# A change to a kernel

A Trainium2 kernel in raw Bass for eight cores. Each change is traced through the code before it is run; then its result is given, and at the end why.

## The inputs

From the reference program:

~~~python
kernel_name = 'mk_macaron_d1_jaxref_1024_153f2c'
def setup_inputs(seed: int = 0):
    np.random.seed(seed)
    _w = jnp.asarray
    def _L0_attn_setup():
        import jax, jax.numpy as jnp
        import numpy as np
        B, S, D = (4, 4096, 1024)
        C = 8.0
        key = jax.random.key(seed)
        k_x, k_wa, k_wx, k_ba, k_bx, k_lam = jax.random.split(key, 6)
        x = jax.random.normal(k_x, (B, S, D), dtype=jnp.float32)
        std = 1.0 / np.sqrt(D)
        Wa = jax.random.normal(k_wa, (D, D), dtype=jnp.float32) * std
        Wx = jax.random.normal(k_wx, (D, D), dtype=jnp.float32) * std
        ba = jax.random.normal(k_ba, (D,), dtype=jnp.float32) * 0.02
        bx = jax.random.normal(k_bx, (D,), dtype=jnp.float32) * 0.02
        u = jax.random.uniform(k_lam, (D,), dtype=jnp.float32, minval=0.9, maxval=0.999)
        Lam = -jnp.log(jnp.power(u, -1.0 / C) - 1.0)
        return {'x': x, 'Wa': Wa, 'Wx': Wx, 'ba': ba, 'bx': bx, 'Lam': Lam}
    _L0_attn_in = _L0_attn_setup()
    def _L0_ffn_setup():
        import jax, jax.numpy as jnp
        import numpy as np
        EPS = 1e-05
        def rmsnorm(x):
            return x * jax.lax.rsqrt(jnp.mean(x * x, axis=-1, keepdims=True) + EPS)
        def act_quant(x):
            scale = 127.0 / jnp.clip(jnp.max(jnp.abs(x), axis=-1, keepdims=True), 1e-05)
            q = jnp.clip(jnp.round(x * scale), -128.0, 127.0) / scale
            return x + jax.lax.stop_gradient(q - x)
        def weight_quant(w):
            scale = 1.0 / jnp.clip(jnp.mean(jnp.abs(w)), 1e-05)
            q = jnp.clip(jnp.round(w * scale), -1.0, 1.0) / scale
            return w + jax.lax.stop_gradient(q - w)
        def bitlinear(x, w, b):
            xq = act_quant(rmsnorm(x))
            wq = weight_quant(w)
            return jnp.einsum('bsd,fd->bsf', xq, wq) + b
        key = jax.random.key(seed)
        k0, k1, k2 = jax.random.split(key, 3)
        B, S, D, F = (2, 8192, 1024, 4096)
        x = jax.random.normal(k0, (B, S, D), dtype=jnp.float32)
        w1 = jax.random.normal(k1, (F, D), dtype=jnp.float32) * (1.0 / np.sqrt(D))
        b1 = jnp.zeros((F,), dtype=jnp.float32)
        w2 = jax.random.normal(k2, (D, F), dtype=jnp.float32) * (1.0 / np.sqrt(F))
        b2 = jnp.zeros((D,), dtype=jnp.float32)
        return {'x': x, 'w1': w1, 'b1': b1, 'w2': w2, 'b2': b2}
    _L0_ffn_in = _L0_ffn_setup()
    _d = {
        "L0_attn_x": _L0_attn_in["x"],
        "L0_attn_Wa": _L0_attn_in["Wa"],
        "L0_attn_Wx": _L0_attn_in["Wx"],
        "L0_attn_ba": _L0_attn_in["ba"],
        "L0_attn_bx": _L0_attn_in["bx"],
        "L0_attn_Lam": _L0_attn_in["Lam"],
        "L0_ffn_w1": _L0_ffn_in["w1"],
        "L0_ffn_b1": _L0_ffn_in["b1"],
        "L0_ffn_w2": _L0_ffn_in["w2"],
        "L0_ffn_b2": _L0_ffn_in["b2"],
    }
    _x0 = _d["L0_attn_x"]
    _d["L0_attn_x"] = jax.random.normal(jax.random.fold_in(jax.random.key(seed), 1), (16, 4096, 1024), dtype=_x0.dtype)
    del _x0
    return _d
~~~

## The kernel

This version passes the check below. Parts that the changes do not touch are left out, as marked.

~~~python
import numpy as np
import ml_dtypes
from contextlib import ExitStack
import concourse.bass as bass
import concourse.mybir as mybir
from concourse.bass_utils import run_bass_kernel_spmd
F32 = mybir.dt.float32
BF16 = mybir.dt.bfloat16
F16 = mybir.dt.float16
F8 = mybir.dt.float8e4
I8 = mybir.dt.int8
AF = mybir.ActivationFunctionType
ALU = mybir.AluOpType
AX = mybir.AxisListType
D = 1024
F = 4096
NCORES = 8
EPS = 1e-5
C_GRIF = 8.0
ENGINES = ("sync", "tensor", "vector", "scalar", "gpsimd")
class Sched:
    DONE = {"tensor": "sT", "vector": "sV", "scalar": "sS", "gpsimd": "sG"}
    def __init__(self, nc, semnames):
        self.nc = nc
        self.sems = {}
        self.count = {n: 0 for n in semnames}
        self.semnames = semnames
        self.q = {e: [] for e in ENGINES}
        self.entry = {}
    def make_sems(self, stack):
        for n in self.semnames:
            self.sems[n] = stack.enter_context(self.nc.semaphore(n))
    def fence(self, toks):
        self.entry = {e: list(toks) for e in ENGINES}
    def queue(self, eng, fn, sem, n, waits):
        waits = [w for w in list(waits) + self.entry.pop(eng, []) if w is not None]
        for s, v in waits:
            if v > self.count[s]:
                raise AssertionError(f"wait on future {s}: {v} > {self.count[s]}")
        self.q[eng].append((tuple(waits), fn, sem, n))
        self.count[sem] += n
        return (sem, self.count[sem])
    def put(self, eng, fn, waits=()):
        return self.queue(eng, fn, self.DONE[eng], 1, waits)
    def dma(self, sem, dst, src, waits=()):
        return self.queue("sync", lambda q: q.dma_start(dst, src), sem, 16, waits)
    def tok(self, sem):
        return (sem, self.count[sem])
    def flush(self, block):
# ... lines 50 to 53 left out
            def body(engine, ops=ops):
                passed = {}
                for waits, fn, sem, n in ops:
                    for s, v in waits:
                        if passed.get(s, 0) >= v:
                            continue
                        engine.wait_ge(self.sems[s], v)
                        passed[s] = v
                    fn(engine).then_inc(self.sems[sem], n)
            getattr(block, eng)(body)
        self.q = {e: [] for e in ENGINES}
def build_program(B_core=2, S_seq=4096):
    NTOK = B_core * S_seq
    GPERSEQ = S_seq // 128
    nc = bass.Bass("TRN2", target_bir_lowering=False)
    x_in = nc.dram_tensor("L0_attn_x", [B_core, S_seq, D], F32, kind="ExternalInput").ap()
    wa_in = nc.dram_tensor("L0_attn_Wa", [D, D], F32, kind="ExternalInput").ap()
    wx_in = nc.dram_tensor("L0_attn_Wx", [D, D], F32, kind="ExternalInput").ap()
    ba_in = nc.dram_tensor("L0_attn_ba", [D], F32, kind="ExternalInput").ap()
    bx_in = nc.dram_tensor("L0_attn_bx", [D], F32, kind="ExternalInput").ap()
    lam_in = nc.dram_tensor("L0_attn_Lam", [D], F32, kind="ExternalInput").ap()
    w1_in = nc.dram_tensor("L0_ffn_w1", [F, D], F32, kind="ExternalInput").ap()
    b1_in = nc.dram_tensor("L0_ffn_b1", [F], F32, kind="ExternalInput").ap()
    w2_in = nc.dram_tensor("L0_ffn_w2", [D, F], F32, kind="ExternalInput").ap()
    b2_in = nc.dram_tensor("L0_ffn_b2", [D], F32, kind="ExternalInput").ap()
    id_f_in = nc.dram_tensor("ident_f32", [128, 128], F32, kind="ExternalInput").ap()
    nc.dram_tensor("ident_f16", [128, 128], F16, kind="ExternalInput")
    id_b_in = nc.dram_tensor("ident_bf16", [128, 128], BF16, kind="ExternalInput").ap()
    y_out = nc.dram_tensor("y", [B_core, S_seq, D], F32, kind="ExternalOutput").ap()
    xs1 = nc.dram_tensor("xs1", [B_core, S_seq, D], F32, kind="Internal").ap()
    xs2 = nc.dram_tensor("xs2", [B_core, S_seq, D], F32, kind="Internal").ap()
    wg = nc.dram_tensor("wg", [8, 128, 2 * D], BF16, kind="Internal").ap()
    sch = Sched(nc, ["sC", "sW", "sLA", "sLB", "sOA", "sOB", "sGL", "sGO", "sWA", "sWB", "sWC",
                     "sT", "sV", "sS", "sG"]
                + [f"sR{i}" for i in range(34)] + [f"sH{i}" for i in range(6)])
    put, dma = sch.put, sch.dma
    def gtile(g):
        return g // GPERSEQ, (g % GPERSEQ) * 128
    with ExitStack() as top:
        sch.make_sems(top)
        sb = lambda name, shape, dt=F32: top.enter_context(nc.sbuf_tensor(name, shape, dt))
        w1T = sb("w1T", [128, 8 * F], F8)
        w2T = sb("w2T", [128, 32 * D], F8)
        ident_f = sb("ident_f", [128, 128])
        ident_b = sb("ident_b", [128, 128], BF16)
        nhalf = sb("nhalf", [128, 1])
        coef_h = sb("coef_h", [128, 8])
        ba_h = sb("ba_h", [128, 8])
        bx_h = sb("bx_h", [128, 8])
        carry = sb("carry", [128, 8])
        wM1 = sb("wM1", [128, 1])
        wM2h = sb("wM2h", [128, 1])
        sw1 = sb("sw1", [128, 1])
        sw2 = sb("sw2", [128, 1])
        def weights(early):
            NB = 26
            with ExitStack() as ph:
                psb = lambda n, shape, dt=F32: ph.enter_context(
                    nc.sbuf_tensor("p0" + n, shape, dt))
                ring = [psb(f"_ring{i}", [128, 1024]) for i in range(NB)]
                junk = psb("_junk", [128, 1024], BF16)
                t8 = [psb(f"_t8{i}", [128, 1024], I8) for i in range(4)]
                ones = psb("_ones", [128, 128])
                sums = psb("_sums", [128, 64])
                tot = psb("_tot", [128, 4])
                vec8 = [psb(f"_vec{i}", [8, 128]) for i in range(3)]
                pq = [ph.enter_context(nc.psum_tensor(f"p0_q{i}", [128, 1024], BF16))
                      for i in range(4)]
                pc = ph.enter_context(nc.psum_tensor("p0_c", [128, 512], F32))
                buf = [r[:] for r in ring]
                buf += [w2T[:, i * 4096:(i + 1) * 4096].bitcast(F32) for i in range(8)]
                put("vector", lambda v: v.memset(nhalf[:], -0.5))
                t_ones = put("vector", lambda v: v.memset(ones[:], 1.0))
                slot_free = [None] * len(buf)
                slot_load = [None] * len(buf)
                issued = [0]
                st = {}
                def load_to(i, src):
                    slot_load[i] = dma(f"sR{i}", buf[i], src, [slot_free[i], slot_load[i]])
                    return i, slot_load[i]
                def fetch(src):
                    i = issued[0] % NB
                    issued[0] += 1
                    return load_to(i, src) + (issued[0],)
                def abs_sum(i, ld, n):
                    if n % 2 == 0:
                        t = put("scalar", lambda s: s.activation(
                            junk[:], buf[i], AF.Abs, accum_out=sums[:, n:n + 1]),
                            waits=[ld, st.get("junk")])
                        st["junk"] = t
                    else:
                        t = put("vector", lambda v: v.tensor_reduce(
                            sums[:, n:n + 1], buf[i], axis=AX.X, op=ALU.add,
                            apply_absolute_value=True), waits=[ld])
                    slot_free[i] = t
                    st["sum" + t[0]] = t
                def mean(n0, sw, wm, deq, c):
                    a = put("vector", lambda v: v.reduce_sum(
                        tot[:, c:c + 1], sums[:, n0:n0 + 32], axis=AX.X),
                        waits=[st["sumsS"], st["sumsV"]])
                    a = put("tensor", lambda t: t.matmul(
                        pc[:, c:c + 1], ones[:], tot[:, c:c + 1], start=True, stop=True),
                        waits=[a, t_ones])
                    a = put("vector", lambda v: v.tensor_scalar(
                        tot[:, c + 2:c + 3], pc[:, c:c + 1], 1.0 / (F * D), EPS,
                        op0=ALU.mult, op1=ALU.max), waits=[a])
                    st["pc"] = a
                    t_s = put("vector", lambda v: v.reciprocal(sw[:], tot[:, c + 2:c + 3]),
                              waits=[a])
                    put("vector", lambda v: v.tensor_single_scalar(
                        wm[:], tot[:, c + 2:c + 3], deq, op=ALU.mult), waits=[a])
                    return t_s
                def ternary(i, ld, sw, t_s, n, dst, on_vector):
                    b = n % 4
                    t_q = put("vector", lambda v: v.tensor_single_scalar(
                        t8[b][:], buf[i], sw[:], op=ALU.mult),
                        waits=[ld, t_s, st.get("tmm%d" % b)])
                    slot_free[i] = t_q
                    words = t8[b][:].bitcast(BF16)
                    for k in range(4):
                        t_m = put("tensor", lambda t, k=k: t.transpose(
                            pq[b][:, k * 128:(k + 1) * 128],
                            words[:, k * 128:(k + 1) * 128], ident_b[:]),
                            waits=[t_q, t_c, st.get("tev%d" % b)] if k == 0 else [])
                    st["tmm%d" % b] = t_m
                    src = pq[b][:, 0:512].bitcast(I8).rearrange("p (k c i) -> p k i c", k=4, i=2)
                    out = dst.rearrange("p (k i) c -> p k i c", i=2)
                    if on_vector:
                        t_e = put("vector", lambda v: v.tensor_scalar(
                            out, src, 1.0, -1.0, op0=ALU.min, op1=ALU.max,
                            saturate=False), waits=[t_m])
                    else:
                        t_e = put("scalar", lambda s: s.activation(
                            out, src, AF.Sign, saturate=False), waits=[t_m])
                    st["tev%d" % b] = t_e
                w1r = w1T[:].rearrange("p (k f) -> p k f", k=8)
                w2r = w2T[:].rearrange("p (k d) -> p k d", k=32)
                def rows1(c):
                    return w1_in[c * 128:(c + 1) * 128, :]
                def rows2(c):
                    d, f = c // 4 * 128, c % 4 * 1024
                    return w2_in[d:d + 128, f:f + 1024]
                def dst1(c):
                    return w1r[:, :, c * 128:(c + 1) * 128]
                def dst2(c):
                    db, fq = c // 4, c % 4
                    return w2r[:, fq * 8:(fq + 1) * 8, db * 128:(db + 1) * 128]
                held = {}
                for c in range(32):
                    held[c] = load_to(NB + c, rows1(c)) if c < 8 else fetch(rows1(c))[:2]
                    abs_sum(*held[c], c)
                dma("sC", ident_f[:], id_f_in)
                dma("sC", ident_b[:], id_b_in)
                for i, vin in enumerate((lam_in, ba_in, bx_in)):
                    dma("sC", vec8[i][:], vin.rearrange("(c p) -> c p", p=128))
                t_c = sch.tok("sC")
                t_s1 = mean(0, sw1, wM1, 1.0 / 127.0, 0)
                n = 0
                held2 = {}
                for c in list(range(8, 32)) + list(range(8)):
                    ternary(*held[c], sw1, t_s1, n, dst1(c), n % 8 == 7)
                    held2[n] = fetch(rows2(n))
                    abs_sum(*held2[n][:2], 32 + n)
                    n += 1
                for i, (dst, mul) in enumerate(((coef_h, 1.0), (ba_h, 0.5), (bx_h, 0.5))):
                    t_v = put("tensor", lambda t, i=i: t.transpose(
                        pc[:, 8 + i * 8:16 + i * 8], vec8[i][:], ident_f[0:8, 0:8]),
                        waits=[t_c, st["pc"]])
                    t_v = put("vector", lambda v, i=i, dst=dst, mul=mul:
                              v.tensor_single_scalar(dst[:], pc[:, 8 + i * 8:16 + i * 8],
                                                     mul, op=ALU.mult), waits=[t_v])
                    st["pc"] = t_v
                    if i == 0:
                        t_l = t_v
                t_l = put("scalar", lambda s: s.activation(
                    coef_h[:], coef_h[:], AF.Exp, scale=-1.0), waits=[t_l])
                t_l = put("scalar", lambda s: s.activation(
                    coef_h[:], coef_h[:], AF.Ln, bias=1.0), waits=[t_l])
                put("vector", lambda v: v.tensor_single_scalar(
                    coef_h[:], coef_h[:], -0.5 * C_GRIF, op=ALU.mult), waits=[t_l])
                early()
                t_s2 = mean(32, sw2, wM2h, 0.5 / 127.0, 1)
                late = [c for c in range(32) if issued[0] - held2[c][2] < NB]
                again = [c for c in range(32) if c not in late]
                for c in late:
                    ternary(*held2[c][:2], sw2, t_s2, n, dst2(c), n % 3 == 2)
                    n += 1
                    if again:
                        e = again.pop(0)
                        held2[e] = fetch(rows2(e))
                        late.append(e)
            return [sch.tok(s) for s in ("sT", "sV", "sS")]
        def plan():
            n_tiles = NTOK // 128
            n1 = n3 = 0
            slots = []
            while n3 < n_tiles:
                i = len(slots)
                due = n1 < n_tiles and 1 + 3 * (n1 // 2) - (n1 % 2 == 0) <= i
                if not due and n3 < n_tiles and i >= 5 + 3 * (n3 // 2) + 6 and n3 < n1:
                    slots.append((3, n3))
                    n3 += 1
                elif n1 < n_tiles:
                    slots.append((1, n1))
                    n1 += 1
                else:
                    slots.append(None)
            return slots
        def stream_phase():
            NX = 4
            NW = 3
            TW = 256
            NG = NTOK // TW
            PERSEQ = S_seq // TW
            slots = plan()
            tiles = [s for s in slots if s is not None]
            tile_at = {}
            for j, s in enumerate(slots):
                if s is not None:
                    tile_at[j] = len(tile_at)
            with ExitStack() as ph:
                psb = lambda n, shape, dt=F32: ph.enter_context(nc.sbuf_tensor(n, shape, dt))
                b2c = psb("f_b2c", [128, D])
                xb = [psb(f"f_xb{i}", [128, D]) for i in range(NX)]
                xc = psb("f_xc", [128, D])
                q1 = psb("f_q1", [128, D], I8)
                q1T = [psb(f"f_q1T{i}", [128, D], F16) for i in range(2)]
                bnb = psb("f_bnb", [128, 12])
                cols = [psb(f"f_col{i}", [128, 32]) for i in range(3)]
                aux = [ph.enter_context(nc.psum_tensor(f"aux{i}", [128, 512], F32))
                       for i in range(2)]
                with nc.Block("stream") as blk:
                    T = [dict() for _ in tiles]
                    G = [dict() for _ in range(NG)]
# ... lines 288 to 293 left out
                    def tile(j):
                        return tile_at.get(j)
                    def before(n, k):
                        return T[n - k] if n >= k else {}
                    def next_aux():
                        i = aux_n[0] % 2
                        aux_n[0] += 1
                        return i
                    def col(n, i, w=1):
                        return cols[n % 3][:, i:i + w]
                    MEAN, VAR, MX1, S1, VV, KK, C1, GM, MX2, S2, SQ, MS, RS, C2 = (
                        0, 1, 2, 3, 4, 5, 6, 8, 12, 13, 14, 16, 17, 18)
                    def load(n):
                        kind, m = tiles[n]
                        waits = [before(n, NX).get("stored"), before(n, 2).get("load")]
                        if kind == 3:
                            waits.append(G[m // 2]["stored"])
                        b, r = gtile(m)
                        T[n]["load"] = dma("sLA" if n % 2 == 0 else "sLB", xb[n % NX][:],
                                           (x_in if kind == 1 else xs2)[b, r:r + 128, :], waits)
                    def stats(n):
                        tj = T[n]
                        x = xb[n % NX]
                        prev3 = before(n, 3)
                        put("vector", lambda v: v.bn_stats(bnb[:, 0:6], x[:, 0:512]),
                            waits=[tj["load"], before(n, 1).get("mv")])
                        a = put("vector", lambda v: v.bn_stats(bnb[:, 6:12], x[:, 512:1024]))
                        mv = put("vector", lambda v: v.bn_aggr(col(n, MEAN, 2), bnb[:]),
                                 waits=[a, prev3.get("out"), prev3.get("c2"), prev3.get("q2")])
                        tj["mv"] = mv
                        tj["xc"] = put("vector", lambda v: v.tensor_single_scalar(
                            xc[:], x[:], col(n, MEAN), op=ALU.subtract),
                            waits=[mv, before(n, 1).get("q1")])
                        tj["xb2"] = put("gpsimd", lambda g: g.tensor_tensor(
                            x[:], x[:], b2c[:], op=ALU.add), waits=tok_b2 + [tj["xc"]])
                    def quant1(n):
                        tj = T[n]
                        mx = put("vector", lambda v: v.reduce_max(
                            col(n, MX1), xc[:], axis=AX.X, apply_absolute_value=True),
                            waits=[tj["xc"]])
                        a = put("vector", lambda v: v.tensor_scalar(
                            col(n, S1), col(n, MX1), 1e-10, 1.0 / 127.0,
                            op0=ALU.max, op1=ALU.mult), waits=[mx])
                        s1 = put("vector", lambda v: v.reciprocal(col(n, S1), col(n, S1)),
                                 waits=[a])
                        tj["q1"] = put("scalar", lambda s: s.activation(
                            q1[:], xc[:], AF.Copy, scale=col(n, S1)),
                            waits=[s1, before(n, 1).get("t1")])
                        a = put("gpsimd", lambda g: g.tensor_scalar(
                            col(n, VV), col(n, VAR), 1.0 + EPS, EPS * EPS,
                            op0=ALU.mult, op1=ALU.add), waits=[tj["mv"]])
                        a = put("gpsimd", lambda g: g.tensor_tensor(
                            col(n, KK), col(n, VV), nhalf[:], op=ALU.pow), waits=[a])
                        a = put("gpsimd", lambda g: g.tensor_scalar(
                            col(n, C1), col(n, MX1), col(n, KK), EPS,
                            op0=ALU.mult, op1=ALU.max), waits=[a, mx])
                        tj["c1"] = put("gpsimd", lambda g: g.tensor_tensor(
                            col(n, C1), col(n, C1), wM1[:], op=ALU.mult), waits=[a])
                    def transp(src, blocks, dst, waits_pe, waits_act):
                        i = next_aux()
                        words = src.bitcast(BF16)
                        out = aux[i][:].bitcast(BF16)
                        for c in range(blocks):
                            a = put("tensor", lambda t, c=c: t.transpose(
                                out[:, c * 128:(c + 1) * 128],
                                words[:, c * 128:(c + 1) * 128], ident_b[:]),
                                waits=(waits_pe + aux_free[i]) if c == 0 else [])
                        pair = out[:, 0:blocks * 128].bitcast(I8).rearrange(
                            "p (c t i) -> p c i t", t=128, i=2)
# ... lines 363 to 367 left out
                    def t1(n):
                        T[n]["t1"], T[n]["q1T"] = transp(
                            q1[:], 4, q1T[n % 2][:], [T[n]["q1"]], [before(n, 2).get("mm1")])
                    def mm1(n, p):
                        tj = T[n]
                        i = p % 2
# ... lines 374 to 382 left out
                        tj["mm1"] = a
                    def evict1(n, p):
                        tj = T[n]
                        prev = before(n, 1)
                        i = p % 2
                        sl = slice(p * 1024, (p + 1) * 1024)
                        ev = put("vector", lambda v: v.scalar_tensor_tensor(
                            hg[:, sl], pm[i][:], col(n, C1), b1c[:, sl],
                            op0=ALU.mult, op1=ALU.add),
                            waits=[tj["mm1"], tj["c1"], prev.get("q2"), prev.get("sq"), tok_b1])
                        pm_free[i] = ev
                        tj["gelu%d" % p] = put("scalar", lambda s: s.activation(
                            hg[:, sl], hg[:, sl], AF.Gelu), waits=[ev])
                    def gmax(n, p):
                        sl = slice(p * 1024, (p + 1) * 1024)
                        T[n]["gm"] = put("vector", lambda v: v.reduce_max(
                            col(n, GM + p), hg[:, sl], axis=AX.X, apply_absolute_value=True),
                            waits=[T[n]["gelu%d" % p]])
                    def square(n, hf):
                        tj = T[n]
                        sl = slice(hf * 2048, (hf + 1) * 2048)
                        tj["sq"] = put("scalar", lambda s: s.activation(
                            sqj[:], hg[:, sl], AF.Square, accum_out=col(n, SQ + hf)),
                            waits=[tj["gelu%d" % (2 * hf + 1)], tj.get("sq"),
                                   before(n, 1).get("sq")])
                    def scale2(n):
                        tj = T[n]
                        mx = put("vector", lambda v: v.reduce_max(
                            col(n, MX2), col(n, GM, 4), axis=AX.X), waits=[tj["gm"]])
                        a = put("vector", lambda v: v.tensor_scalar(
                            col(n, S2), col(n, MX2), 1e-5 * EPS ** 0.5, 1.0 / 127.0,
                            op0=ALU.max, op1=ALU.mult), waits=[mx])
                        tj["s2"] = put("vector", lambda v: v.reciprocal(
                            col(n, S2), col(n, S2)), waits=[a])
                        tj["mx2"] = mx
                    def quant2(n, p):
                        sl = slice(p * 1024, (p + 1) * 1024)
                        T[n]["q2"] = put("vector", lambda v: v.tensor_single_scalar(
                            q2[:, sl], hg[:, sl], col(n, S2), op=ALU.mult),
                            waits=[T[n]["s2"], before(n, 1).get("t2")])
                    def scale2b(n):
                        tj = T[n]
                        a = put("gpsimd", lambda g: g.tensor_tensor(
                            col(n, MS), col(n, SQ), col(n, SQ + 1), op=ALU.add),
                            waits=[tj["sq"]])
                        a = put("gpsimd", lambda g: g.tensor_scalar(
                            col(n, MS), col(n, MS), 1.0 / F, EPS, op0=ALU.mult, op1=ALU.add),
# ... lines 430 to 432 left out
                        a = put("gpsimd", lambda g: g.tensor_scalar(
                            col(n, C2), col(n, MX2), col(n, RS), EPS,
                            op0=ALU.mult, op1=ALU.max), waits=[a, tj["mx2"]])
                        tj["c2"] = put("gpsimd", lambda g: g.tensor_tensor(
                            col(n, C2), col(n, C2), wM2h[:], op=ALU.mult), waits=[a])
                    def t2(n, g):
                        T[n]["t2"], T[n]["q2T%d" % g] = transp(
                            q2[:, g * 2048:(g + 1) * 2048], 8,
                            q2T[:, g * 2048:(g + 1) * 2048],
                            [T[n]["q2"]], [before(n, 1).get("mm2")])
# ... lines 443 to 469 left out
                            done1[m] = tj["stored"]
                    gate_prep = {}
                    def g_before(t):
                        return G[t - 1] if t >= 1 else gate_prep
                    def gate_fetch(u):
                        src, c = (wa_in, wx_in)[u // 8], u % 8
                        gate_prep["load%d" % u] = dma(
                            "sH%d" % (u % 6), raw[u % 6], src[c * 128:(c + 1) * 128, :],
                            [gate_prep.get("load%d" % (u - 6)), gate_prep.get("cast%d" % (u - 6))])
                    def gate_piece(u):
                        i = next_aux()
                        h = u % 2
                        a = put("vector", lambda v: v.tensor_copy(half16[h], raw[u % 6]),
                                waits=[gate_prep["load%d" % u], gate_prep.get("tr%d" % (u - 2))])
                        gate_prep["cast%d" % u] = a
                        out = aux[i][:].bitcast(BF16)
                        for k in range(8):
                            b = put("tensor", lambda t, k=k: t.transpose(
                                out[:, k * 128:(k + 1) * 128],
                                half16[h][:, k * 128:(k + 1) * 128], ident_b[:]),
                                waits=[a] + aux_free[i] if k == 0 else [])
                        gate_prep["tr%d" % u] = b
                        e = put("scalar", lambda s: s.copy(staged[h], out),
                                waits=[b, gate_prep.get("wg%d" % (u - 2))])
                        aux_free[i] = [e]
                        gate_prep["wg%d" % u] = dma(
                            "sWA" if h == 0 else "sWB",
                            wg[u % 8, :, u // 8 * D:(u // 8 + 1) * D], staged[h],
                            [e, gate_prep.get("wg%d" % (u - 2))])
                        gate_prep["scan0"] = gate_prep["scan1"] = a
                        gate_prep["gates"] = b
                        if u + 6 < 16:
                            gate_fetch(u + 6)
                    def g_rows(ap, t):
                        b, r = gtile(2 * t)
                        return ap[b, r:r + TW, :].rearrange("(m p) d -> p m d", p=128)
                    def g_load(t):
                        waits = [done1[2 * t], done1[2 * t + 1], g_before(t).get("load")]
                        if t >= 2:
                            waits.append(G[t - 2]["stored"])
                        G[t]["load"] = dma("sGL", xg[t % 2][:].rearrange("p (m d) -> p m d", m=2),
                                           g_rows(xs1, t), waits)
                    wg_load = [None] * NW
                    wg_free = [None] * NW
                    def g_weights(t, c):
                        i = (8 * t + c) % NW
                        wg_load[i] = dma(("sWA", "sWB", "sWC")[i], gw[i][:], wg[c],
                                         [wg_free[i], wg_load[i], gate_prep["wg14"],
                                          gate_prep["wg15"]])
                    def g_stats(t, m):
# ... lines 520 to 522 left out
                        put("vector", lambda v: v.bn_stats(gbn[:, o:o + 6], x[:, 0:512]),
                            waits=[G[t]["load"], g_before(t).get("mv%d" % m)])
                        a = put("vector", lambda v: v.bn_stats(gbn[:, o + 6:o + 12],
                                                               x[:, 512:1024]))
# ... lines 527 to 533 left out
                    def g_norm(t, m):
                        x = xg[t % 2][:, m * D:(m + 1) * D]
                        cl = gcol[m]
                        last = G[t].get("tin0") if m == 1 else g_before(t).get("tin1")
                        G[t]["xn%d" % m] = put("vector", lambda v: v.tensor_scalar(
                            xn[:], x, cl[:, 0:1], cl[:, 3:4],
                            op0=ALU.subtract, op1=ALU.mult),
                            waits=[G[t]["rs%d" % m], last])
                    def g_tr_in(t, m, h):
                        i = next_aux()
                        for c in range(4):
                            k = h * 4 + c
                            a = put("tensor", lambda q, c=c, k=k: q.transpose(
                                aux[i][:, c * 128:(c + 1) * 128],
                                xn[:, k * 128:(k + 1) * 128], ident_f[:]),
                                waits=[G[t]["xn%d" % m]] + aux_free[i] if c == 0 else [])
                        G[t]["tin%d" % m] = a
                        src = aux[i][:].rearrange("p (k w) -> p k w", k=4)
# ... lines 552 to 588 left out
                    def half(h):
                        return slice(h * 4 * TW, (h + 1) * 4 * TW)
                    def g_decay(t, h):
                        for c in range(4 * h, 4 * h + 4):
                            sl = slice(c * TW, (c + 1) * TW)
                            a = put("scalar", lambda s, sl=sl, c=c: s.activation(
                                ar[:, sl], ar[:, sl], AF.Exp, scale=coef_h[:, c:c + 1],
                                bias=coef_h[:, c:c + 1]), waits=[G[t]["bi%d" % h]])
                        G[t]["a%d" % h] = a
                    def g_root(t, h):
                        last = G[t].get("b0") if h == 1 else g_before(t).get("b1")
                        a = put("scalar", lambda s: s.activation(
                            sq[:], ar[:, half(h)], AF.Square),
                            waits=[G[t]["a%d" % h], last, gate_prep["wg14"], gate_prep["wg15"]])
                        G[t]["s%d" % h] = put("scalar", lambda s: s.activation(
                            sq[:], sq[:], AF.Sqrt, scale=-0.25, bias=0.25), waits=[a])
                    def g_gated(t, h):
                        G[t]["p%d" % h] = put("vector", lambda v: v.scalar_tensor_tensor(
                            bi[:, half(h)], bi[:, half(h)], 1.0, xnT[:, half(h)],
                            op0=ALU.add, op1=ALU.mult),
                            waits=[G[t]["bi%d" % h], G[t]["xnT%d" % h]])
# ... lines 610 to 626 left out
                    def g_tr_out(t, m, h):
                        i = next_aux()
                        for c in range(4):
                            o = (h * 4 + c) * TW + m * 128
                            a = put("tensor", lambda q, c=c, o=o: q.transpose(
                                aux[i][:, c * 128:(c + 1) * 128],
                                xnT[:, o:o + 128], ident_f[:]),
                                waits=[G[t]["scan%d" % h]] + aux_free[i] if c == 0 else [])
                        G[t]["tout%d" % h] = a
                        o = m * D + h * 512
                        x = xg[t % 2]
                        e = put("vector", lambda v: v.tensor_tensor(
                            x[:, o:o + 512], aux[i][:], x[:, o:o + 512], op=ALU.add),
                            waits=[a, G[t]["xn%d" % m]])
                        aux_free[i] = [e]
                        G[t]["added"] = e
                    def g_store(t):
                        G[t]["stored"] = dma("sGO", g_rows(xs2, t),
                                             xg[t % 2][:].rearrange("p (m d) -> p m d", m=2),
                                             [G[t]["added"], g_before(t).get("stored")])
                    def recur(j, at):
                        if j < 4 and at >= 0:
                            gate_piece(4 * j + at)
                        if j == 4 and at == 0:
                            for c in range(NW):
                                g_weights(0, c)
                        if j < 2:
                            return
                        t, stage = (j - 5) // 3, (j - 5) % 3
                        live = 0 <= t < NG
                        if stage == 0:
                            if at == -1 and 1 <= t <= NG:
                                g_tr_out(t - 1, 0, 1)
                                g_tr_out(t - 1, 1, 1)
                                g_store(t - 1)
                            if live and at == 0:
                                g_tr_in(t, 0, 0)
                            if live and at == 1:
                                g_tr_in(t, 0, 1)
                                g_norm(t, 1)
                            if live and at == 2:
                                g_tr_in(t, 1, 0)
                            if live and at == 3:
                                g_tr_in(t, 1, 1)
                            if at == 3 and t + 1 < NG:
                                g_load(t + 1)
                        elif stage == 1:
                            if live and at >= 0:
                                for c in ((0, 1, 2), (3, 4, 5), (6, 7), ())[at]:
                                    g_gate(t, c)
                            if live and at == 1:
                                g_gated(t, 0)
                                g_decay(t, 0)
                                g_root(t, 0)
                            if at in (0, 1) and t + 1 < NG:
                                g_stats(t + 1, at)
                            if at == 2 and t + 1 < NG:
                                g_norm(t + 1, 0)
                            if live and at == 2:
                                g_scan(t, 0)
                        elif live:
                            if at == -1:
                                g_decay(t, 1)
                                g_gated(t, 1)
                            if at == 0:
                                g_root(t, 1)
                            if at == 1:
                                g_scan(t, 1)
                            if at == 2:
                                g_tr_out(t, 0, 0)
                                g_tr_out(t, 1, 0)
                    def ahead(j):
                        if tile(j) is not None:
                            load(tile(j))
                    def early():
                        ahead(0)
                        ahead(1)
                        dma("sC", b2c[:], bass.AP(b2_in.tensor, 0, [[0, 128], [1, D]]))
                        tok_b2.append(put("gpsimd", lambda g: g.tensor_single_scalar(
                            b2c[:], b2c[:], 0.5, op=ALU.mult), waits=[sch.tok("sC")]))
                        stats(0)
                        quant1(0)
                        t1(0)
                    sch.fence(weights(early))
                    b1c = psb("f_b1c", [128, F])
                    hg = psb("f_h", [128, F])
                    sqj = psb("f_sqj", [128, 2048], BF16)
                    q2 = psb("f_q2", [128, F], I8)
                    q2T = psb("f_q2T", [128, F], F16)
                    xg = [psb(f"g_xg{i}", [128, 2 * D]) for i in range(2)]
                    xn = psb("g_xn", [128, D])
                    xnT = psb("g_xnT", [128, 8 * TW])
                    xnB = psb("g_xnB", [128, 8 * TW], BF16)
                    ar = psb("g_ar", [128, 8 * TW])
# ... lines 721 to 724 left out
                    gcol = [psb(f"g_col{i}", [128, 8]) for i in range(2)]
                    pm = [ph.enter_context(nc.psum_tensor(f"f_pm{i}", [128, 1024], F32))
                          for i in range(2)]
                    po = ph.enter_context(nc.psum_tensor("f_po", [128, 1024], F32))
                    xnT_r = xnT[:].rearrange("p (k w) -> p k w", k=8)
                    xnB_r = xnB[:].rearrange("p (k w) -> p k w", k=8)
                    raw = [r[:, i * D:(i + 1) * D] for r in (xnT, ar, bi) for i in range(2)]
                    half16 = [xnB[:, i * D:(i + 1) * D] for i in range(2)]
                    staged = [sq[:].bitcast(BF16)[:, i * D:(i + 1) * D] for i in range(2)]
                    dma("sC", b1c[:], bass.AP(b1_in.tensor, 0, [[0, 128], [1, F]]))
                    tok_b1 = sch.tok("sC")
                    for u in range(len(raw)):
                        gate_fetch(u)
                    for j in range(len(slots) + 1):
                        cur, nxt, pre = tile(j), tile(j + 1), tile(j - 1)
                        ahead(j + 2)
                        if cur is not None:
                            mm1(cur, 0)
                            evict1(cur, 0)
                        if nxt is not None:
# ... lines 745 to 790 left out
        with nc.Block("fin") as blk:
            @blk.sync
            def _(q):
                for s in ("sOA", "sOB", "sGO"):
                    q.wait_ge(sch.sems[s], sch.count[s])
                q.nop()
    return nc
_NC_CACHE = {}
def _get_nc(B_core, S_seq):
    key = (B_core, S_seq)
    if key not in _NC_CACHE:
        _NC_CACHE[key] = build_program(B_core, S_seq)
    return _NC_CACHE[key]
def kernel(L0_attn_x, L0_attn_Wa, L0_attn_Wx, L0_attn_ba, L0_attn_bx, L0_attn_Lam,
           L0_ffn_w1, L0_ffn_b1, L0_ffn_w2, L0_ffn_b2):
    x = np.ascontiguousarray(np.asarray(L0_attn_x, dtype=np.float32))
    B, S, _ = x.shape
# ... lines 808 to 832 left out
~~~

## The check

Each version is built for the chip and then run in the instruction-level simulator with its race detector on. The run must end, and the outputs must be finite and agree with the reference within bounds. A version can fail by a data race, a semaphore race, a deadlock, NaN or inf, wrong values, a read of memory that it has not written, or a refusal by the build. The simulator fills memory that was never written with NaN and refuses most reads of bytes that still belong to an earlier tile.

## Change 1, to the kernel above

~~~diff
--- before.py
+++ after.py
@@ -85,7 +85,7 @@
     wg = nc.dram_tensor("wg", [8, 128, 2 * D], BF16, kind="Internal").ap()
     sch = Sched(nc, ["sC", "sW", "sLA", "sLB", "sOA", "sOB", "sGL", "sGO", "sWA", "sWB", "sWC",
                      "sT", "sV", "sS", "sG"]
-                + [f"sR{i}" for i in range(34)] + [f"sH{i}" for i in range(6)])
+                + [f"sR{i}" for i in range(32)] + [f"sH{i}" for i in range(6)])
     put, dma = sch.put, sch.dma
     def gtile(g):
         return g // GPERSEQ, (g % GPERSEQ) * 128
@@ -105,8 +105,9 @@
         wM2h = sb("wM2h", [128, 1])
         sw1 = sb("sw1", [128, 1])
         sw2 = sb("sw2", [128, 1])
-        def weights(early):
-            NB = 26
+        def weights(spare, begin, early):
+            NB = 22
+            LAG = 6
             with ExitStack() as ph:
                 psb = lambda n, shape, dt=F32: ph.enter_context(
                     nc.sbuf_tensor("p0" + n, shape, dt))
@@ -122,6 +123,7 @@
                 pc = ph.enter_context(nc.psum_tensor("p0_c", [128, 512], F32))
                 buf = [r[:] for r in ring]
                 buf += [w2T[:, i * 4096:(i + 1) * 4096].bitcast(F32) for i in range(8)]
+                buf += spare
                 put("vector", lambda v: v.memset(nhalf[:], -0.5))
                 t_ones = put("vector", lambda v: v.memset(ones[:], 1.0))
                 slot_free = [None] * len(buf)
@@ -163,7 +165,7 @@
                     put("vector", lambda v: v.tensor_single_scalar(
                         wm[:], tot[:, c + 2:c + 3], deq, op=ALU.mult), waits=[a])
                     return t_s
-                def ternary(i, ld, sw, t_s, n, dst, on_vector):
+                def rounded(i, ld, sw, t_s, n):
                     b = n % 4
                     t_q = put("vector", lambda v: v.tensor_single_scalar(
                         t8[b][:], buf[i], sw[:], op=ALU.mult),
@@ -176,15 +178,17 @@
                             words[:, k * 128:(k + 1) * 128], ident_b[:]),
                             waits=[t_q, t_c, st.get("tev%d" % b)] if k == 0 else [])
                     st["tmm%d" % b] = t_m
+                def clipped(n, dst, on_vector):
+                    b = n % 4
                     src = pq[b][:, 0:512].bitcast(I8).rearrange("p (k c i) -> p k i c", k=4, i=2)
                     out = dst.rearrange("p (k i) c -> p k i c", i=2)
                     if on_vector:
                         t_e = put("vector", lambda v: v.tensor_scalar(
                             out, src, 1.0, -1.0, op0=ALU.min, op1=ALU.max,
-                            saturate=False), waits=[t_m])
+                            saturate=False), waits=[st["tmm%d" % b]])
                     else:
                         t_e = put("scalar", lambda s: s.activation(
-                            out, src, AF.Sign, saturate=False), waits=[t_m])
+                            out, src, AF.Sign, saturate=False), waits=[st["tmm%d" % b]])
                     st["tev%d" % b] = t_e
                 w1r = w1T[:].rearrange("p (k f) -> p k f", k=8)
                 w2r = w2T[:].rearrange("p (k d) -> p k d", k=32)
@@ -200,7 +204,7 @@
                     return w2r[:, fq * 8:(fq + 1) * 8, db * 128:(db + 1) * 128]
                 held = {}
                 for c in range(32):
-                    held[c] = load_to(NB + c, rows1(c)) if c < 8 else fetch(rows1(c))[:2]
+                    held[c] = load_to(NB + c, rows1(c)) if c < 10 else fetch(rows1(c))[:2]
                     abs_sum(*held[c], c)
                 dma("sC", ident_f[:], id_f_in)
                 dma("sC", ident_b[:], id_b_in)
@@ -208,13 +212,18 @@
                     dma("sC", vec8[i][:], vin.rearrange("(c p) -> c p", p=128))
                 t_c = sch.tok("sC")
                 t_s1 = mean(0, sw1, wM1, 1.0 / 127.0, 0)
-                n = 0
                 held2 = {}
-                for c in list(range(8, 32)) + list(range(8)):
-                    ternary(*held[c], sw1, t_s1, n, dst1(c), n % 8 == 7)
-                    held2[n] = fetch(rows2(n))
-                    abs_sum(*held2[n][:2], 32 + n)
-                    n += 1
+                order1 = list(range(10, 32)) + list(range(10))
+                for n in range(32 + LAG):
+                    if n < 32:
+                        rounded(*held[order1[n]], sw1, t_s1, n)
+                        held2[n] = fetch(rows2(n))
+                    if n == 2:
+                        begin()
+                    if 2 <= n < 34:
+                        clipped(n - 2, dst1(order1[n - 2]), n % 8 == 7)
+                    if n >= LAG:
+                        abs_sum(*held2[n - LAG][:2], 32 + n - LAG)
                 for i, (dst, mul) in enumerate(((coef_h, 1.0), (ba_h, 0.5), (bx_h, 0.5))):
                     t_v = put("tensor", lambda t, i=i: t.transpose(
                         pc[:, 8 + i * 8:16 + i * 8], vec8[i][:], ident_f[0:8, 0:8]),
@@ -233,15 +242,16 @@
                     coef_h[:], coef_h[:], -0.5 * C_GRIF, op=ALU.mult), waits=[t_l])
                 early()
                 t_s2 = mean(32, sw2, wM2h, 0.5 / 127.0, 1)
-                late = [c for c in range(32) if issued[0] - held2[c][2] < NB]
-                again = [c for c in range(32) if c not in late]
-                for c in late:
-                    ternary(*held2[c][:2], sw2, t_s2, n, dst2(c), n % 3 == 2)
-                    n += 1
-                    if again:
-                        e = again.pop(0)
-                        held2[e] = fetch(rows2(e))
-                        late.append(e)
+                order2 = [c for c in range(32) if issued[0] - held2[c][2] < NB]
+                again = [c for c in range(32) if c not in order2]
+                order2 += again
+                for n in range(32 + 2):
+                    if n < 32:
+                        rounded(*held2[order2[n]][:2], sw2, t_s2, 32 + n)
+                    if n >= 2:
+                        clipped(30 + n, dst2(order2[n - 2]), n % 4 == 3)
+                    if n < len(again):
+                        held2[again[n]] = fetch(rows2(again[n]))
             return [sch.tok(s) for s in ("sT", "sV", "sS")]
         def plan():
             n_tiles = NTOK // 128
@@ -273,6 +283,7 @@
                     tile_at[j] = len(tile_at)
             with ExitStack() as ph:
                 psb = lambda n, shape, dt=F32: ph.enter_context(nc.sbuf_tensor(n, shape, dt))
+                b1c = psb("f_b1c", [128, F])
                 b2c = psb("f_b2c", [128, D])
                 xb = [psb(f"f_xb{i}", [128, D]) for i in range(NX)]
                 xc = psb("f_xc", [128, D])
@@ -389,7 +400,7 @@
                         ev = put("vector", lambda v: v.scalar_tensor_tensor(
                             hg[:, sl], pm[i][:], col(n, C1), b1c[:, sl],
                             op0=ALU.mult, op1=ALU.add),
-                            waits=[tj["mm1"], tj["c1"], prev.get("q2"), prev.get("sq"), tok_b1])
+                            waits=[tj["mm1"], tj["c1"], prev.get("q2"), prev.get("sq")] + tok_b2)
                         pm_free[i] = ev
                         tj["gelu%d" % p] = put("scalar", lambda s: s.activation(
                             hg[:, sl], hg[:, sl], AF.Gelu), waits=[ev])
@@ -476,12 +487,16 @@
                         gate_prep["load%d" % u] = dma(
                             "sH%d" % (u % 6), raw[u % 6], src[c * 128:(c + 1) * 128, :],
                             [gate_prep.get("load%d" % (u - 6)), gate_prep.get("cast%d" % (u - 6))])
+                    def gate_cast(u):
+                        if u < 16:
+                            gate_prep["cast%d" % u] = put("vector", lambda v: v.tensor_copy(
+                                half16[u % 2], raw[u % 6]),
+                                waits=[gate_prep["load%d" % u], gate_prep.get("tr%d" % (u - 2))])
                     def gate_piece(u):
+                        gate_cast(u + 1)
                         i = next_aux()
                         h = u % 2
-                        a = put("vector", lambda v: v.tensor_copy(half16[h], raw[u % 6]),
-                                waits=[gate_prep["load%d" % u], gate_prep.get("tr%d" % (u - 2))])
-                        gate_prep["cast%d" % u] = a
+                        a = gate_prep["cast%d" % u]
                         out = aux[i][:].bitcast(BF16)
                         for k in range(8):
                             b = put("tensor", lambda t, k=k: t.transpose(
@@ -645,9 +660,11 @@
                                              xg[t % 2][:].rearrange("p (m d) -> p m d", m=2),
                                              [G[t]["added"], g_before(t).get("stored")])
                     def recur(j, at):
-                        if j < 4 and at >= 0:
-                            gate_piece(4 * j + at)
-                        if j == 4 and at == 0:
+                        if j == 1 and at == -1:
+                            gate_cast(0)
+                        if 1 <= j < 5 and at >= 0:
+                            gate_piece(4 * (j - 1) + at)
+                        if j == 5 and at == 0:
                             for c in range(NW):
                                 g_weights(0, c)
                         if j < 2:
@@ -698,17 +715,18 @@
                     def ahead(j):
                         if tile(j) is not None:
                             load(tile(j))
-                    def early():
+                    def begin():
                         ahead(0)
                         ahead(1)
+                        dma("sC", b1c[:], bass.AP(b1_in.tensor, 0, [[0, 128], [1, F]]))
                         dma("sC", b2c[:], bass.AP(b2_in.tensor, 0, [[0, 128], [1, D]]))
+                    def early():
                         tok_b2.append(put("gpsimd", lambda g: g.tensor_single_scalar(
                             b2c[:], b2c[:], 0.5, op=ALU.mult), waits=[sch.tok("sC")]))
                         stats(0)
                         quant1(0)
                         t1(0)
-                    sch.fence(weights(early))
-                    b1c = psb("f_b1c", [128, F])
+                    sch.fence(weights([xb[2][:], xb[3][:]], begin, early))
                     hg = psb("f_h", [128, F])
                     sqj = psb("f_sqj", [128, 2048], BF16)
                     q2 = psb("f_q2", [128, F], I8)
@@ -731,8 +749,6 @@
                     raw = [r[:, i * D:(i + 1) * D] for r in (xnT, ar, bi) for i in range(2)]
                     half16 = [xnB[:, i * D:(i + 1) * D] for i in range(2)]
                     staged = [sq[:].bitcast(BF16)[:, i * D:(i + 1) * D] for i in range(2)]
-                    dma("sC", b1c[:], bass.AP(b1_in.tensor, 0, [[0, 128], [1, F]]))
-                    tok_b1 = sch.tok("sC")
                     for u in range(len(raw)):
                         gate_fetch(u)
                     for j in range(len(slots) + 1):
~~~

### Trace

1. The diff, in order.
 - sR semaphores go from 34 to 32.
 - `weights` takes `spare, begin, early`; NB goes 26 to 22; LAG = 6 is new.
 - `buf += spare` appends xb[2] and xb[3].
 - `ternary` splits into `rounded` (t8, pq, PE) and `clipped` (pq to w1T/w2T), with the clip two trips later.
 - The first pass parks 10 chunks outside the ring; abs_sum of w2 lags by 6; `begin()` runs at n == 2.
 - The second w2 pass becomes a fixed `order2` loop.
 - b1c is allocated before `weights`; its DMA moves into `begin`; `tok_b1` becomes `tok_b2`.
 - The gate cast (half16, raw) is separated and issued one piece ahead; gate pieces move to j = 1..4, the first `g_weights` to j = 5.
 - Left out, and not guessed at, among others: part of flush, transp, mm1, mm2, outp, g_gate, g_scan, g_stats, g_tr_in and the body of the main loop.

2. Slot count. buf is 22 ring + 8 w2T pieces + 2 spare = 32, so `sR{i}` runs 0..31, which matches range(32). `load_to(NB + c)` for c = 0..9 takes slots 22..31; c = 10..31 take 22 fetches, slots 0..21.

3. First pass slots. order1 = 10..31, 0..9. At n = 0, `rounded` reads slot 0 and sets slot_free[0] = t_q; fetch number 22 goes to slot 0 and waits for it. At n = 21 the slot is 21. At n = 22 `rounded` reads slot 22 (w2T), while fetch number 44 goes to slot 0, which holds held2[0]. Is held2[0] summed by then? abs_sum(held2[0]) is queued at n = 6 and sets slot_free[0], so the load waits for it. At n = 31 the fetch goes to slot 9, whose sum was queued at n = 15. The last sums come at n = 37, index 63; the second `mean` waits for both sumsS and sumsV. Closed.

4. The t8 and pq banks. `clipped(n - 2)` reads `st["tmm%d" % b]` with b = (n-2)%4. At loop trip 5, rounded(5) has set tmm1 and clipped(3) reads tmm3, set at trip 3. The next overwrite of tmm3 is trip 7. PE at trip 7 waits tev3, set by clipped(3) at trip 5. t_q at trip 7 waits tmm3. In the second loop the indices are 32+n and 30+n, so the residues continue: rounded(32) waits tev0 of clipped(28). Vector-side clips take index n-2 with n%8 == 7, for example index 5; PE needs t_q5, queued before it on Vector, and tev1, from clipped(1) at trip 3. No cycle. pq tiles are one 2 KiB bank each, and each engine handover carries a token, so the PSUM bank rule of the Trainium skill holds.

5. Second pass. issued = 54, held2[c][2] = 23 + c, and 54 - 23 - c < 22 gives c = 10..31. These sit in slots 10..21 and 0..9. again = 0..9. At n = 0 rounded reads held2[10] in slot 10, then fetch 54 goes to 54%22 = 10 and waits that t_q. At n = 9 the slot is 19. held2[0] is consumed at n = 22, long after its fetch. All 32 dst2 are written by n = 33.

6. w2T as a buffer against w2T as a result. Its pieces are last read by t_q at trips 22..29. The second pass's clips wait on PE transposes that wait a t_q of index 32 or more, later on Vector and behind t_s2. Closed.

7. The spare buffers. xb[2], xb[3] are read by t_q at trips 30 and 31. `begin` calls only `ahead(0)` and `ahead(1)`, which fill xb[0], xb[1]. load(2) comes from `ahead(j + 2)` after the fence; the first sync entry after the fence (a `gate_fetch`) waits on sT, sV, sS. Closed.

8. Space. Ring loses 4 × 4096 = 16384 bytes per partition in the weight phase; b1c adds F × 4 = 16384. Peak there is equal, and the later phase holds the same tensors. The raw, half16 and hg memory that reuses the ring is behind the fence.

9. b1c's wait. Both b1c and b2c DMAs use sC: 5 × 16 = 80, then 96, 112. `early` takes `sch.tok("sC")` = 112 on gpsimd, whose token is in tok_b2. evict1 waits `+ tok_b2`, so both transfers have landed. tok_b2 is a list, as `waits=tok_b2 + [tj["xc"]]` shows; `early` fills it before evict1 is queued.

10. Can b1c's increments meet PE's wait sC >= 80? Sync issues b1c after fetch 2, which waits t_q of trips 0..2; those t_q have no tmm wait. So no token puts b1c after PE's `t_c` wait. The Trainium skill says two DMAs in flight on one semaphore can fill each other's count. This is a real weakness on paper. In time, the five small DMAs were issued before `mean` was reached, PE meets t_c right after t_q0, and b1c is issued behind t_q2, so the count is then 80 from the right five. The earlier version also has gpsimd's wait at 96 beside b1c, issued behind a fence without sG, and it passes; that is no proof for PE's wait. The point stays open as a small risk.

11. Gate prep. cast(0) at j = 1, at = -1; piece u calls gate_cast(u+1), waiting load(u+1) and tr(u-1). Trip u = 0: load1 exists from the initial six, tr(-1) is None. u = 5: load6 was fetched in piece 0. u = 14: cast 15 waits load15 (piece 9) and tr13. u = 15: gate_cast(16) does nothing. gate_fetch(u+6) waits cast(u), which already exists. half16[(u+1)%2] was last read by tr(u-1). Closed; the call with at = -1 at j = 1 is in unseen lines, though stages 0 and 2 rely on the same value.

12. Moved stages. Pieces end at j = 4, at = 3. g_load(0) at j = 2 and g_stats/g_norm at j = 3 write xg, gbn, gcol, xn, none of them gate buffers. The first xnT write is g_tr_in(0, …) at j = 5, after piece 15, with scan0/scan1 = cast15 and gates = tr15 as before. g_root waits wg14 and wg15 for sq. g_weights(0, …) at j = 5 finds wg14/wg15 set, and the first g_gate is at j = 6.

13. Weighing. Slot rotation, clip lag, spare buffers and gate shift all close. The riskiest new access is the load of xb[2] over a weight chunk, closed by `sch.fence(weights(...))`. The one open matter is sC's wait at 80 beside the earlier b1c DMA; if anything fails it is a semaphore race there. The forecast is a pass.

Verdict before the run: it passes the check (chance of passing: 77 in 100).

### Result

The version failed with a semaphore race.

~~~text
SemaphoreRace: SP (I-93) increments semaphore 100:sC from 80 to 96 and is not ordered after PE (I-1852)'s wait for it >= 80, which can be met by SP (I-77) (incremented it to 16), SP (I-78) (incremented it to 32), SP (I-79) (incremented it to 48), SP (I-80) (incremented it to 64), SP (I-81) (incremented it to 80) and also by SP (I-78) (incremented it to 32), SP (I-79) (incremented it to 48), SP (I-80) (incremented it to 64), SP (I-81) (incremented it to 80) and this update: on hardware the wait may pass after either.
~~~

## Trying a fix

Step 10 of the trace found this. I-77 to I-81 are the five small loads, I-93 is b1c's load in `begin` taking sC from 80 to 96, and I-1852 is PE's `t_c` wait; b2c's load repeats the slip. Both need their own semaphore.

~~~diff
--- before.py
+++ after.py
@@ -84,5 +84,5 @@
     xs2 = nc.dram_tensor("xs2", [B_core, S_seq, D], F32, kind="Internal").ap()
     wg = nc.dram_tensor("wg", [8, 128, 2 * D], BF16, kind="Internal").ap()
-    sch = Sched(nc, ["sC", "sW", "sLA", "sLB", "sOA", "sOB", "sGL", "sGO", "sWA", "sWB", "sWC",
+    sch = Sched(nc, ["sC", "sB", "sW", "sLA", "sLB", "sOA", "sOB", "sGL", "sGO", "sWA", "sWB", "sWC",
                      "sT", "sV", "sS", "sG"]
                 + [f"sR{i}" for i in range(32)] + [f"sH{i}" for i in range(6)])
@@ -719,9 +719,9 @@
                         ahead(0)
                         ahead(1)
-                        dma("sC", b1c[:], bass.AP(b1_in.tensor, 0, [[0, 128], [1, F]]))
-                        dma("sC", b2c[:], bass.AP(b2_in.tensor, 0, [[0, 128], [1, D]]))
+                        dma("sB", b1c[:], bass.AP(b1_in.tensor, 0, [[0, 128], [1, F]]))
+                        dma("sB", b2c[:], bass.AP(b2_in.tensor, 0, [[0, 128], [1, D]]))
                     def early():
                         tok_b2.append(put("gpsimd", lambda g: g.tensor_single_scalar(
-                            b2c[:], b2c[:], 0.5, op=ALU.mult), waits=[sch.tok("sC")]))
+                            b2c[:], b2c[:], 0.5, op=ALU.mult), waits=[sch.tok("sB")]))
                         stats(0)
                         quant1(0)
~~~

In the printed lines sC now ends at 80, so PE's wait counts every increment it can receive. sB receives only two loads, and gpsimd waits for the full 32; `evict1` still reaches b1c through `tok_b2`. The list of semaphores grows by one to 55, the number before change 1. Buffers and their order are unchanged. The remaining risk is a later fault that this early stop hid, in the gate shift or in left-out lines. Chance of passing: 88 in 100.

The patched version passed the check.

The run confirms that the race on `sC` is gone and that no later fault follows in the check; the patched version was not run on a chip. The patch cures the fault and gives up no overlap. "Grows by one to 55, the number before change 1" is false: 16 names, 32 `sR` and 6 `sH` make 54. "Both need their own semaphore" is too strong: making both loads wait for PE's first transpose would also order them.

## Why change 1 failed

The rule follows from the message and the Trainium skill's DMA page: on a semaphore that only DMAs raise, as `sC` here, an increment that a wait does not count must be ordered after that wait or after the increments it does count. Before the change, the fence's `sT` token protected PE's wait from `b1c`, and w2 fetches behind `tmm` protected it from `b2c`. A chip is exposed in the same way: PE could transpose with part of an identity not landed. The harm depends on timing.

The trace in hindsight. Step 10 went wrong. It found the exact pair, then argued "In time, the five small DMAs were issued before `mean` was reached ... so the count is then 80 from the right five". Issue order is not completion, and the detector asks for an ordering. The `waits` of `rounded` and `load_to`, followed back, showed no PE token from behind the `t_c` wait, and the step itself wrote that no token puts `b1c` after that wait.

Its comparison with the kernel before the change gave no support for a pass either. The pair that it named there, gpsimd's wait at 96 against `b1c`, is not the pair that failed, and a pass with it unreported does not clear PE's wait. Step 13 then forecast a pass over what it called the one open matter, though `b2c`'s load, issued right behind `b1c`'s with no wait of its own, stood open beside the same PE wait. The patched version, which moves only these two loads and gpsimd's wait to `sB`, passed, so the slots, clip lag, spare buffers and gate shift that the trace closed raised nothing in the check.

To carry over. When a DMA on a shared semaphore is added or moved earlier, list every wait on a lower count of that semaphore and look for a chain of waits and program order that puts its issue after that wait, or after all the increments that the wait counts; without one, treat the wait as raced whatever the likely timing.
